# A change to a kernel

A Trainium2 kernel in Tile for eight cores. Each change is traced through the code before it is run; then its result is given, and at the end why.

## The inputs

From the reference program:

~~~python
kernel_name = 'mk_decoder_postln_d1_seqx_r8_1d619e'
~~~

The reference program's inputs, by name, type and shape, before any split over the cores:

~~~text
x: bfloat16 [4, 256, 128]
ctx_1024: bfloat16 [4, 256, 128]
L0_attn_w_qkv: bfloat16 [128, 384]
L0_attn_b_qkv: bfloat16 [384]
L0_attn_w_out: bfloat16 [128, 128]
L0_attn_b_out: bfloat16 [128]
L0_xattn_Wq: bfloat16 [128, 128]
L0_xattn_bq: bfloat16 [128]
L0_xattn_Wk: bfloat16 [128, 128]
L0_xattn_bk: bfloat16 [128]
L0_xattn_Wv: bfloat16 [128, 128]
L0_xattn_bv: bfloat16 [128]
L0_xattn_Wo: bfloat16 [128, 128]
L0_xattn_bo: bfloat16 [128]
L0_ffn_router_w: bfloat16 [16, 128]
L0_ffn_gate_up_w: bfloat16 [16, 128, 256]
L0_ffn_down_w: bfloat16 [16, 128, 128]
L0_ffn_shared_gate_w: bfloat16 [256, 128]
L0_ffn_shared_up_w: bfloat16 [256, 128]
L0_ffn_shared_down_w: bfloat16 [128, 256]
~~~

## The kernel

This version passes the check below.

~~~python
import ml_dtypes
import numpy as np
import concourse.bass as bass
from concourse import mybir
AF = mybir.ActivationFunctionType
ALU = mybir.AluOpType
AX = mybir.AxisListType
dt = mybir.dt
F32, F16, BF16 = dt.float32, dt.float16, dt.bfloat16
SHIFT = 6.5
NEG = -30000.0
R8 = 8 ** -0.5
DEN_LO, DEN_HI, PMAX = 2e-3, 6e4, 6e4
def input_shard_spec():
    return {
        "x": (("core_a", "core_b"), None, None),
        "ctx_1024": (("core_a", "core_b"), None, None),
    }
def _tables():
    p = np.arange(128)
    eye = np.eye(128)
    perm = np.zeros((128, 128))
    perm[p ^ 4, p] = 1.0
    k, q = np.arange(64)[:, None], np.arange(64)[None, :]
    nb = np.zeros((128, 2, 64))
    nb[:64, 0] = np.where(k <= q, 0.0, NEG)
    nb[:64, 1] = np.where(q <= k, 0.0, NEG)
    ii = np.zeros((128, 128))
    ii[:64] = np.concatenate([np.eye(64), np.eye(64)], 1)
    hm = (p[:, None] // 8 % 4 == np.arange(4)[None, :]).astype(np.float32)
    inv = 1.0 / 10000.0 ** (2.0 * (p % 4).astype(np.float32) / 8.0)
    ang = inv[:, None] * np.arange(256, dtype=np.float32)[None, :]
    cos, sin = np.cos(ang), np.sin(ang) * np.where(p % 8 < 4, -1.0, 1.0)[:, None]
    f = lambda *a: np.concatenate(a, 1).astype(np.float16)
    b = lambda *a: np.concatenate(a, 1).astype(ml_dtypes.bfloat16).view(np.float16)
    ch = np.concatenate([hm.view(np.float16), f(hm)], 1)
    return ch, np.concatenate([f(eye, nb.reshape(128, 128), ii), b(perm)], 1), f(cos, sin)
def kernel(tc, ins, outs):
    nc = tc.nc
    out = outs[0][:, :, :]
    ins = {k: v[tuple(slice(None) for _ in v.shape)] for k, v in ins.items()}
    with tc.sbuf_pool(name="sb", bufs=1) as sb, tc.psum_pool(name="ps", bufs=1) as ps:
        every = sb.tile([128, 1024], BF16, name="every")
        with tc.manual_schedule():
            body = _Body(tc, nc, ins, sb, ps, every)
            mine = body.run()
        with tc.If(body.flag < 4096):
            body.safe()
        with tc.collective(replica_groups=[list(range(8))], shared_outs=[every[:]], sems=1) as cc:
            (recv,) = cc.sems
            cc.remote_dma_broadcast_einops(every[:], mine[:], remote_sem=recv, repeat="R (a b) f -> S (R a) (b f)", sizes={"b": 8})
            cc.wait_inc(recv, 16, acquire=[every[:]])
        nc.sync.dma_start(out=out.rearrange("b s f -> (b s f)").rearrange("(p k) -> p k", p=128), in_=every[:])
class _Body:
    def __init__(self, tc, nc, ins, sb, ps, every):
        self.tc, self.nc, self.ins, self.sb, self.ps, self.every = tc, nc, ins, sb, ps, every
        self.sfx = ""
    def T(self, shape, dtype, name):
        return self.sb.tile(shape, dtype, name=name + self.sfx)
    def M(self, shape=(128, 512), dtype=F32):
        return self.ps.tile(list(shape), dtype, name="m", tag="m", bufs=2)
    def D(self, shape=(128, 2, 512), dtype=F32):
        return self.ps.tile(list(shape), dtype, name="D", tag="D", bufs=3)
    def warm(self, ap, n):
        for _ in range(n):
            w = ap.shape[-1]
            rhs = self.wz[:].unsqueeze(1).broadcast_to([128, w // 128, 128])
            self.nc.tensor.matmul(ap.rearrange("p (a b) -> p a b", b=128), lhsT=self.wz[:], rhs=rhs, start=True, stop=True)
    def clamp(self, p):
        self.nc.vector.tensor_scalar(out=p, in0=p, scalar1=PMAX, scalar2=None, op0=ALU.min)
    def attn_out(self, po, rc, pt, between=lambda: None):
        DVE, PE = self.nc.vector, self.nc.tensor
        DVE.reciprocal(out=rc, in_=po[:, :, 8])
        on = self.T([128, 16, 8], F16, "on")
        DVE.tensor_tensor(out=on[:], in0=po[:, :, 0:8], in1=rc.unsqueeze(2).broadcast_to([128, 16, 8]), op=ALU.mult)
        between()
        PE.transpose(pt[:], on[:].rearrange("p h d -> p (h d)"), self.id16)
        oT = self.T([128, 128], F16, "oT")
        DVE.tensor_copy(out=oT[:], in_=pt[:])
        return oT
    def rstd(self, py, pvar, sq=None):
        ACT, PE = self.nc.scalar, self.nc.tensor
        sq = self.T([128, 128], F16, "sq")
        ACT.activation(sq[:], py, AF.Square, scale=128 ** -0.5)
        PE.matmul(pvar[:], lhsT=self.onesm[:], rhs=sq[:], start=True, stop=True)
        lr = self.T([128, 2, 128], F32, "lr")
        ACT.activation(lr[:, 0], pvar[:], AF.Ln, bias=1e-5)
        ACT.activation(lr[:, 1], lr[:, 0], AF.Exp, scale=-0.5)
        return lr[:, 1]
    def run(self):
        nc, ins, T, M, D = self.nc, self.ins, self.T, self.M, self.D
        PE, ACT, DVE, POOL, SP = nc.tensor, nc.scalar, nc.vector, nc.gpsimd, nc.sync
        chnp, c1np, c2np = _tables()
        chd = nc.inline_tensor(chnp, name="tab_ch")
        c1d = nc.inline_tensor(c1np, name="tab_c1")
        c2d = nc.inline_tensor(c2np, name="tab_c2")
        xo = T([128, 2, 128], BF16, "xo")
        ch = T([128, 12], F16, "ch")
        c1 = T([128, 512], F16, "c1")
        wqkv = T([128, 384], BF16, "wqkv")
        bqkv = T([128, 384], BF16, "bqkv")
        ctx = T([128, 2, 128], BF16, "ctx")
        wx = T([128, 4, 128], BF16, "wx")
        c2 = self.c2 = T([128, 2, 256], F16, "c2")
        wout = T([128, 128], BF16, "wout")
        bx = T([128, 5, 128], BF16, "bx")
        rw = T([16, 128], BF16, "rw")
        sgu = T([128, 2, 2, 128], BF16, "sgu")
        sd = T([128, 2, 128], BF16, "sd")
        gu = self.gu = T([128, 16, 256], BF16, "gu")
        dw = self.dw = T([128, 16, 128], BF16, "dw")
        def row(k):
            return ins[k].rearrange("(o e) -> o e", o=1)
        own = self.own = T([128, 128], F16, "own")
        DVE.memset(own[:], 0.0)
        DVE.memset(bqkv[:], 0.0)
        SP.dma_start(out=xo[:], in_=ins["x"][0].rearrange("(t p) d -> p t d", p=128))
        ACT.dma_start(out=wqkv[:], in_=ins["L0_attn_w_qkv"])
        SP.dma_start(out=bqkv[0:1, :], in_=row("L0_attn_b_qkv"))
        SP.dma_start(out=ch[:], in_=chd[:])
        SP.dma_start(out=ctx[:], in_=ins["ctx_1024"][0].rearrange("(t p) d -> p t d", p=128))
        SP.dma_start(out=c1[:], in_=c1d[:])
        SP.dma_start(out=wx[:, 0, :], in_=ins["L0_xattn_Wk"])
        SP.dma_start(out=c2[:].rearrange("p a b -> p (a b)"), in_=c2d[:])
        SP.dma_start(out=wout[:], in_=ins["L0_attn_w_out"])
        SP.dma_start(out=wx[:, 2, :], in_=ins["L0_xattn_Wq"])
        SP.dma_start(out=wx[:, 1, :], in_=ins["L0_xattn_Wv"])
        SP.dma_start(out=wx[:, 3, :], in_=ins["L0_xattn_Wo"])
        SP.dma_start(out=sgu[:, 0], in_=ins["L0_ffn_shared_gate_w"].rearrange("(t p) d -> p t d", p=128))
        SP.dma_start(out=sgu[:, 1], in_=ins["L0_ffn_shared_up_w"].rearrange("(t p) d -> p t d", p=128))
        SP.dma_start(out=sd[:], in_=ins["L0_ffn_shared_down_w"].rearrange("c (t s) -> c t s", t=2))
        SP.dma_start(out=rw[:], in_=ins["L0_ffn_router_w"])
        SP.dma_start(out=gu[:], in_=ins["L0_ffn_gate_up_w"].rearrange("e d h -> d e h"))
        SP.dma_start(out=dw[:], in_=ins["L0_ffn_down_w"].rearrange("e h c -> h e c"))
        hmf = ch[:, 0:8].bitcast(F32)
        hm = ch[:, 8:12]
        id16 = self.id16 = c1[:, 0:128]
        ii = self.ii = c1[0:64, 256:384]
        pm = c1[:, 384:512].bitcast(BF16)
        ACT.preload_act_table_set("natural_log_exp_and_others")
        wz = self.wz = T([128, 128], BF16, "wz")
        DVE.memset(wz[:], 0.0)
        ones = self.ones = T([128, 256], BF16, "ones")
        DVE.memset(ones[:], 1.0)
        DVE.memset(bx[:], 0.0)
        bp = T([128, 2, 16, 2, 4], BF16, "bp")
        DVE.memset(bp[:], 0.0)
        half = self.half = DVE.snap(DVE.partition_id() % 2)
        v9 = self.v9 = T([128, 16, 9], F16, "v9")
        vn = self.vn = T([128, 4, 2, 2, 9], F16, "vn")
        pN = self.pN = T([128, 4, 2, 128], F16, "pN")
        cv9 = self.cv9 = T([128, 2, 16, 9], F16, "cv9")
        DVE.memset(v9[:], 1.0)
        DVE.memset(vn[:], 0.0)
        DVE.memset(cv9[:], 1.0)
        for c in range(2):
            DVE.memset(vn[64 * c:64 * c + 64, :, :, c, 8], 1.0)
        onesm = self.onesm = T([128, 128], F16, "onesm")
        DVE.memset(onesm[:], 1.0)
        floor = self.floor = T([128, 16, 9], BF16, "floor")
        DVE.memset(floor[:], 0.0)
        DVE.memset(floor[:, :, 8], 1e-30)
        DVE.memset(pN[:], 0.0)
        ib = self.ib = T([128, 128], BF16, "ib")
        POOL.memset(ib[:], 1.0)
        POOL.affine_select(out=own[0:64], in_=own[0:64], compare_op=ALU.is_ge, fill=NEG, base=64, pattern=[[-1, 128]], channel_multiplier=1)
        POOL.affine_select(out=own[64:128], in_=own[64:128], compare_op=ALU.is_ge, fill=NEG, base=0, pattern=[[1, 128]], channel_multiplier=-1)
        POOL.affine_select(out=ib[:], in_=ib[:], compare_op=ALU.is_equal, fill=0.0, base=0, pattern=[[-1, 128]], channel_multiplier=1)
        rows = ["L0_xattn_bk", "L0_attn_b_out", "L0_xattn_bq", "L0_xattn_bv", "L0_xattn_bo"]
        for n in (0, 2, 1, 4):
            POOL.dma_start(out=bx[0:1, n, :], in_=row(rows[n]))
        poff = POOL.snap(POOL.partition_id() % 2 * 64)
        nbm = self.nbm = T([64, 64], F16, "nbm")
        POOL.tensor_copy(out=nbm[:], in_=c1[0:64, bass.ds(poff + 128, 64)])
        for n, b in enumerate((0, 2)):
            b4 = bx[0:1, b, :].rearrange("p (h a d) -> p h a d", h=16, a=2)
            POOL.tensor_copy(out=bp[0:1, n, :, 0, :], in_=b4[:, :, 1, :])
            POOL.tensor_copy(out=bp[0:1, n, :, 1, :], in_=b4[:, :, 0, :])
        POOL.dma_start(out=bx[0:1, 3, :], in_=row(rows[3]))
        bkp = bp[:, 0].rearrange("p h a d -> p (h a d)")
        bqp = bp[:, 1].rearrange("p h a d -> p (h a d)")
        rec = self.rec = T([128, 32], F32, "rec")
        aoff = self.aoff = ACT.snap(64 - ACT.partition_id() % 2 * 64)
        pkk = D((128, 512))
        sO = [D(), D()]
        def own_mask(j, n):
            PE.matmul(sO[j // 2][:, j % 2, 256 * n:256 * n + 256].rearrange("p (i q) -> p i q", i=2), lhsT=ib[:],
                      rhs=own[:].unsqueeze(1).broadcast_to([128, 2, 128]), start=(n == 0), stop=False)
        self.warm(pkk[:, 0:512], 1)
        self.warm(pkk[:, 0:256], 1)
        for m in range(5):
            own_mask(m // 2, m % 2)
        pxt = M((128, 256), BF16)
        for t in range(2):
            PE.transpose(pxt[:, 128 * t:128 * t + 128], xo[:, t, :], ib[:])
        self.warm(pkk[:, 0:128], 1)
        pq = M((128, 128))
        PE.matmul(pq[:], lhsT=bqkv[:, 0:128], rhs=ones[:, 0:128], start=True, stop=False)
        PE.matmul(pkk[:, 0:192], lhsT=bqkv[:, 128:256], rhs=ones[:, 0:192], start=True, stop=False)
        xT = self.xT = T([128, 256], BF16, "xT")
        DVE.tensor_copy(out=xT[:, 0:128], in_=pxt[:, bass.ds(half * 128, 128)])
        DVE.tensor_copy(out=xT[:, 128:256].rearrange("p (a b) -> p a b", a=2),
                        in_=pxt[:, bass.ds(128 - half * 64, 64)].unsqueeze(1).broadcast_to([128, 2, 64]))
        PE.matmul(pq[:], lhsT=wqkv[:, 0:128], rhs=xT[:, 0:128], start=False, stop=True)
        PE.matmul(pkk[:, 0:128], lhsT=wqkv[:, 128:256], rhs=xT[:, 0:128], start=False, stop=False)
        PE.matmul(pkk[:, 128:192], lhsT=wqkv[:, 128:256], rhs=xT[:, 128:192], start=False, stop=True)
        for m in range(5, 8):
            own_mask(m // 2, m % 2)
        qbd = self.qbd = T([128, 4, 128], F16, "qbd")
        kT = self.kT = T([128, 192], F16, "kT")
        qbn = self.qbn = T([128, 4, 64], F16, "qbn")
        for n in range(2):
            DVE.tensor_tensor(out=qbd[:, 2 * n:2 * n + 2], in0=pq[:].unsqueeze(1).broadcast_to([128, 2, 128]),
                              in1=hm[:, 2 * n:2 * n + 2].unsqueeze(2).broadcast_to([128, 2, 128]), op=ALU.mult)
        DVE.tensor_copy(out=qbn[:], in_=qbd[:, :, bass.ds(64 - half * 64, 64)])
        ACT.activation(kT[:], pkk[:, 0:192], AF.Copy)
        pv2 = M((128, 512))
        pv = pv2[:, 0:256].rearrange("p (a b) -> p a b", a=2)
        for n in range(2):
            for j in range(4):
                r = slice(32 * j, 32 * j + 32)
                PE.matmul(sO[j // 2][:, j % 2, 256 * n:256 * n + 256].rearrange("p (i q) -> p i q", i=2), lhsT=kT[r, 0:128],
                          rhs=qbd[r, 2 * n:2 * n + 2], start=False, stop=(n == 1))
        pO = T([128, 4, 4, 128], F16, "pO")
        sN = [D(), None]
        def nb_scores(t):
            for u in range(2):
                PE.matmul(sN[t][:, u, 0:128].rearrange("p (i q) -> p i q", i=2), lhsT=ii,
                          rhs=nbm[:].unsqueeze(1).broadcast_to([64, 2, 64]), start=True, stop=False)
            for c in range(2):
                for u in range(2):
                    j = 2 * t + u
                    r = slice(32 * j, 32 * j + 32)
                    PE.matmul(sN[t][64 * c:64 * c + 64, u, 0:128].rearrange("p (i q) -> p i q", i=2), lhsT=kT[r, 128:192],
                              rhs=qbn[r, 2 * c:2 * c + 2, :], start=False, stop=True)
        for t in range(2):
            ACT.activation(pO[:, 2 * t:2 * t + 2].rearrange("p j i q -> p j (i q)"), sO[t][:], AF.Exp, scale=R8, bias=-SHIFT)
        pcw = M((128, 4, 128), BF16)
        for t in range(2):
            PE.transpose(pcw[:, t, :], ctx[:, t, :], ib[:])
        for n in range(2):
            PE.transpose(pcw[:, 2 + n, :], wx[:, 0, :], (ib[:], pm)[n])
        for n in range(2):
            PE.matmul(pv[:, n, :], lhsT=xT[:, 128 * n:128 * n + 128], rhs=wqkv[:, 256:384], start=(n == 0), stop=False)
        for n in range(2):
            PE.matmul(pv[:, n, :], lhsT=ones[:, 0:128], rhs=bqkv[:, 256:384], start=False, stop=False)
        pcol = pv2[:, 256:260]
        for n, r in enumerate((bx[:, 1, :], bx[:, 4, :], bx[:, 2, :], bqp)):
            PE.matmul(pcol[:, n:n + 1], lhsT=r, rhs=ones[:, 0:1], start=False, stop=(n == 3))
        self.warm(sN[0][:, 1, :], 1)
        nb_scores(0)
        cm = self.cm = T([128, 128], F16, "cm")
        DVE.tensor_scalar(out=cm[:], in0=id16, scalar1=1.0 / 128, scalar2=None, op0=ALU.subtract)
        st = T([128, 6], F32, "stw")
        mv = T([128, 2], F32, "mvw")
        woc = self.woc = T([128, 128], F16, "woc")
        DVE.bn_stats(out=st[:], in_=wout[:])
        cw = self.cw = T([128, 8, 128], BF16, "cw")
        DVE.tensor_copy(out=cw[:, 0:4], in_=pcw[:])
        DVE.tensor_copy(out=v9[:, :, 0:8], in_=pv[:, 0].rearrange("p (h d) -> p h d", d=8))
        for c in range(2):
            DVE.tensor_copy(out=vn[64 * c:64 * c + 64, :, :, c, 0:8],
                            in_=pv[64 * c:64 * c + 64, 1].rearrange("p (j c i d) -> p j c i d", j=4, c=2, i=2)[:, :, c])
        DVE.bn_aggr(out=mv[:], in_=st[:])
        self.clamp(pO[:, 0:2])
        sN[1] = D()
        cT = cw[:, 0:2].rearrange("p a b -> p (a b)")
        pk = M((128, 2, 256))
        PE.matmul(pk[:, 0, :], lhsT=bx[:, 0, :], rhs=ones[:], start=True, stop=False)
        PE.matmul(pk[:, 1, :], lhsT=bkp, rhs=ones[:], start=False, stop=False)
        PE.matmul(pk[:, 0, :], lhsT=cw[:, 2, :], rhs=cT, start=False, stop=False)
        PE.matmul(pk[:, 1, :], lhsT=cw[:, 3, :], rhs=cT, start=False, stop=True)
        nb_scores(1)
        kcs = T([128, 2, 256], F16, "kcs")
        DVE.tensor_tensor(out=kcs[:], in0=pk[:], in1=c2[:], op=ALU.mult)
        DVE.tensor_scalar(out=woc[:], in0=wout[:], scalar1=mv[:, 0:1], scalar2=None, op0=ALU.subtract)
        bcol = self.bcol = T([128, 4], F32, "bcol")
        DVE.tensor_copy(out=bcol[:], in_=pcol)
        kr = T([128, 256], F16, "kr")
        POOL.tensor_tensor(out=kr[:], in0=kcs[:, 0, :], in1=kcs[:, 1, :], op=ALU.add)
        kbd = self.kbd = T([128, 4, 256], F16, "kbd")
        bcl = self.bcl = T([128, 2], BF16, "bcl")
        POOL.tensor_copy(out=bcl[:], in_=bcol[:, 0:2])
        qb0 = T([128, 128], F16, "qb0")
        qb = self.qb = T([128, 128], F16, "qb")
        POOL.tensor_scalar(out=qb0[:], in0=c2[:, 0, bass.ds(poff * 2, 128)], scalar1=bcol[:, 2:3], scalar2=None, op0=ALU.mult)
        POOL.tensor_scalar(out=qb[:], in0=c2[:, 1, bass.ds(poff * 2, 128)], scalar1=bcol[:, 3:4], scalar2=None, op0=ALU.mult)
        POOL.tensor_tensor(out=qb[:], in0=qb0[:], in1=qb[:], op=ALU.add)
        pcw2 = M((128, 4, 128), BF16)
        for n in range(2):
            PE.transpose(pcw2[:, 1 + n, :], wx[:, 2, :], (ib[:], pm)[n])
        PE.transpose(pcw2[:, 0, :], wx[:, 1, :], ib[:])
        PE.transpose(pcw2[:, 3, :], wout[:], ib[:])
        po = M((128, 16, 9))
        self.pv_own(po, pO, 0)
        near = pN[:].rearrange("p j i q -> p (j i) q")
        for t in range(2):
            ACT.activation(pN[:, 2 * t:2 * t + 2, :, bass.ds(aoff, 64)], sN[t][:, :, 0:128].rearrange("p u (i q) -> p u i q", i=2), AF.Exp, scale=R8, bias=-SHIFT)
        self.clamp(pO[:, 2:4])
        DVE.tensor_scalar(out=near[:, :, bass.ds(64 - half * 64, 64)], in0=near[:, :, bass.ds(64 - half * 64, 64)],
                          scalar1=PMAX, scalar2=None, op0=ALU.min)
        self.pv_own(po, pO, 1)
        self.pv_nb(po)
        ACT.activation(cw[:, 4:8], pcw2[:], AF.Copy)
        s2 = {(0, 0): D(), (0, 1): D()}
        def x_pre(c, ts):
            for i in range(4):
                for j in [2 * t + u for t in ts for u in range(2)]:
                    r = slice(32 * j, 32 * j + 32)
                    PE.matmul(s2[c, j // 2][:, j % 2, 128 * i:128 * i + 128], lhsT=kbd[r, i, 128 * c:128 * c + 128], rhs=qb[r, :],
                              start=(i == 0), stop=False)
        def x_scores(c, ts):
            for i in range(4):
                for j in [2 * t + u for t in ts for u in range(2)]:
                    r = slice(32 * j, 32 * j + 32)
                    PE.matmul(s2[c, j // 2][:, j % 2, 128 * i:128 * i + 128], lhsT=kbd[r, i, 128 * c:128 * c + 128], rhs=q1[r, :],
                              start=False, stop=(i == 3))
        abT = T([128, 2, 2, 128], F16, "abT")
        pab = s2[0, 1]
        PE.matmul(pab[:, 0, 0:256].rearrange("p (a b) -> p a b", a=2), lhsT=cm[:], rhs=cw[:, 5:7], start=True, stop=True)
        ACT.activation(abT[:, 0], pab[:, 0, 0:256].rearrange("p (a b) -> p a b", a=2), AF.Copy)
        wd = s2[0, 0][:, 0, :]
        self.warm(wd, 2)
        PE.matmul(pab[:, 1, 0:256].rearrange("p (a b) -> p a b", a=2), lhsT=cw[:, 7], rhs=abT[:, 0], start=True, stop=True)
        ACT.activation(abT[:, 1], pab[:, 1, 0:256].rearrange("p (a b) -> p a b", a=2), AF.Copy)
        pq2 = D((128, 2, 128))
        pya = M((128, 128))
        pt = M((128, 128), F16)
        oT = self.attn_out(po, rec[:, 0:16], pt, between=lambda: [
            DVE.tensor_scalar(out=kbd[:, i, :], in0=kr[:], scalar1=hmf[:, i:i + 1], scalar2=None, op0=ALU.mult) for i in range(2)])
        for n, rhs in enumerate((xT[:, 0:128], bcl[:, 0:1].broadcast_to([128, 128]))):
            PE.matmul(pya[:], lhsT=cm[:], rhs=rhs, start=(n == 0), stop=False)
            for a in range(2):
                PE.matmul(pq2[:, a, :], lhsT=abT[:, 0, a], rhs=rhs, start=(n == 0 and a == 0), stop=False)
        PE.matmul(pya[:], lhsT=woc[:], rhs=oT[:], start=False, stop=True)
        for a in range(2):
            PE.matmul(pq2[:, a, :], lhsT=abT[:, 1, a], rhs=oT[:], start=False, stop=(a == 1))
        for i in range(2, 4):
            DVE.tensor_scalar(out=kbd[:, i, :], in0=kr[:], scalar1=hmf[:, i:i + 1], scalar2=None, op0=ALU.mult)
        pvar = M((128, 128))
        self.warm(wd[:, 0:256], 1)
        rs1 = self.rstd(pya[:], pvar)
        wm = M()
        x_pre(0, (0, 1))
        self.warm(wm[:], 2)
        qcs = T([128, 2, 128], F16, "qcs")
        DVE.tensor_tensor(out=qcs[:], in0=pq2[:], in1=c2[:, :, bass.ds(half * 128, 128)], op=ALU.mult)
        qr = T([128, 128], F16, "qr")
        DVE.tensor_tensor(out=qr[:], in0=qcs[:, 0], in1=qcs[:, 1], op=ALU.add)
        q1 = self.q1 = T([128, 128], F16, "q1")
        DVE.tensor_tensor(out=q1[:], in0=qr[:], in1=rs1, op=ALU.mult)
        x_scores(0, (0, 1))
        x1h = self.x1h = T([128, 128], F16, "x1h")
        x1f = T([128, 128], F32, "x1f")
        DVE.tensor_tensor(out=x1f[:], in0=pya[:], in1=rs1, op=ALU.mult)
        DVE.tensor_copy(out=x1h[:], in_=x1f[:])
        x1l = self.x1l = T([128, 128], F16, "x1l")
        POOL.tensor_tensor(out=x1l[:], in0=x1f[:], in1=x1h[:], op=ALU.subtract)
        POOL.memset(self.every[0:1, 0:1], 0.0)
        pX = T([128, 2, 4, 4, 128], F16, "pX")
        def x_exp(c, t, n=1):
            for u in range(n):
                js = slice(2 * t + u, 2 * t + u + 3 - n)
                ACT.activation(pX[:, c, js].rearrange("p j i q -> p j (i q)"), s2[c, t][:, u:u + 3 - n], AF.Exp, scale=R8, bias=-SHIFT)
            for u in range(n):
                self.clamp(pX[:, c, 2 * t + u:2 * t + u + 3 - n])
        x_exp(0, 0)
        s2[1, 0] = D()
        x_pre(1, (0,))
        x_scores(1, (0,))
        pcv = M((128, 2, 128))
        for t in range(2):
            PE.matmul(pcv[:, t, :], lhsT=ones[:, 0:128], rhs=bx[:, 3, :], start=(t == 0), stop=False)
        for t in range(2):
            PE.matmul(pcv[:, t, :], lhsT=cw[:, t, :], rhs=cw[:, 4, :], start=False, stop=(t == 1))
        DVE.tensor_copy(out=cv9[:, :, :, 0:8], in_=pcv[:].rearrange("p t (h d) -> p t h d", d=8))
        x_exp(0, 1)
        s2[1, 1] = D()
        self.warm(s2[1, 1][:, 0, :], 2)
        x_pre(1, (1,))
        x_scores(1, (1,))
        x_exp(1, 0)
        pswA = M((128, 7, 128), BF16)
        for a in range(2):
            for t in range(2):
                PE.transpose(pswA[:, 2 * a + t, :], sgu[:, a, t, :], ib[:])
        for t in range(2):
            PE.transpose(pswA[:, 4 + t, :], sd[:, t, :], ib[:])
        PE.transpose(pswA[:, 6, 0:16], rw[:], ib[0:16, 0:16])
        sw = self.sw = T([128, 6, 128], BF16, "sw")
        DVE.tensor_copy(out=sw[:], in_=pswA[:, 0:6, :])
        rwT = self.rwT = T([128, 16], F32, "rwT")
        DVE.tensor_copy(out=rwT[:], in_=pswA[:, 6, 0:16])
        po2 = M((128, 16, 9))
        self.pv_x(po2, pX, 0, 0)
        self.pv_x(po2, pX, 0, 1)
        pwo = M((128, 128))
        PE.matmul(pwo[:], lhsT=wx[:, 3, :], rhs=cm[:], start=True, stop=True)
        wocT = self.wocT = T([128, 128], F16, "wocT")
        DVE.tensor_copy(out=wocT[:], in_=pwo[:])
        x_exp(1, 1, 2)
        py2 = D((128, 512))
        self.y2_pre(py2)
        wd = D()[:, 0, :]
        self.warm(wd, 2)
        self.pv_x(po2, pX, 1, 0)
        self.pv_x(po2, pX, 1, 1)
        pt = M((128, 128), F16)
        self.warm(wd, 2)
        oT2 = self.attn_out(po2, rec[:, 16:32], pt)
        self.warm(wd[:, 0:256], 1)
        PE.matmul(py2[:, 0:128], lhsT=wocT[:], rhs=oT2[:], start=False, stop=True)
        pvar = M((128, 128))
        self.warm(wd[:, 0:256], 1)
        rs2 = self.rstd(py2[:, 0:128], pvar)
        self.warm(wd, 3)
        ACT.preload_act_table_set("silu_and_others")
        self.flag_sum()
        return self.ffn(py2, rs2)
    def pv_own(self, po, pO, t):
        if t == 0:
            self.nc.tensor.matmul(po[:], lhsT=self.onesm[:], rhs=self.floor[:], start=True, stop=False)
        for h in range(8 * t, 8 * t + 8):
            self.nc.tensor.matmul(po[:, h, :], lhsT=pO[:, h // 4, h % 4, :], rhs=self.v9[:, h, :], start=False, stop=False)
    def pv_nb(self, po):
        for j in range(4):
            for i in range(2):
                self.nc.tensor.matmul(po[:, 4 * j + i:4 * j + i + 3:2, :], lhsT=self.pN[:, j, i, :], rhs=self.vn[:, j, i],
                                      start=False, stop=(j == 3 and i == 1))
    def pv_x(self, po, pX, c, t):
        if c == 0 and t == 0:
            self.nc.tensor.matmul(po[:], lhsT=self.onesm[:], rhs=self.floor[:], start=True, stop=False)
        for h in range(8 * t, 8 * t + 8):
            self.nc.tensor.matmul(po[:, h, :], lhsT=pX[:, c, h // 4, h % 4, :], rhs=self.cv9[:, c, h, :], start=False, stop=(c == 1 and h == 15))
    def y2_pre(self, py2):
        PE = self.nc.tensor
        PE.matmul(py2[:, 0:128], lhsT=self.cm[:], rhs=self.x1h[:], start=True, stop=False)
        PE.matmul(py2[:, 0:128], lhsT=self.cm[:], rhs=self.x1l[:], start=False, stop=False)
        PE.matmul(py2[:, 0:128], lhsT=self.cm[:], rhs=self.bcl[:, 1:2].broadcast_to([128, 128]), start=False, stop=False)
    def neg_max_rows(self, mx, nm):
        nc, T, M = self.nc, self.T, self.M
        mb = T([128, 48], BF16, "mb" + nm)
        nc.vector.memset(mb[:], 0.0)
        nc.vector.tensor_scalar(out=mb[:, 0:16], in0=mx, scalar1=-1.0, scalar2=None, op0=ALU.mult)
        nc.vector.scalar_tensor_tensor(out=mb[:, 32:48], in0=mx, scalar=-1.0, in1=mb[:, 0:16], op0=ALU.mult, op1=ALU.subtract)
        pm = M((48, 128), BF16)
        nc.tensor.transpose(pm[:], mb[:], self.ib[:])
        row = T([128, 128], BF16, "mrow" + nm)
        nc.vector.memset(row[:], 0.0)
        nc.vector.tensor_copy(out=row[0:48, :], in_=pm[:])
        return row
    def safe(self):
        nc, T, M, D = self.nc, self.T, self.M, self.D
        PE, ACT, DVE, POOL = nc.tensor, nc.scalar, nc.vector, nc.gpsimd
        self.sfx = "_s"
        ib, kT, qbd, qbn, kbd, cm, cw = self.ib, self.kT, self.qbd, self.qbn, self.kbd, self.cm, self.cw
        rows = [slice(32 * j, 32 * j + 32) for j in range(4)]
        mo = T([128, 16], F32, "mo")
        mn = T([128, 16], F32, "mn")
        near = bass.ds(64 - self.half * 64, 64)
        nbf = T([64, 128], F16, "nbf")
        DVE.memset(nbf[:], NEG)
        DVE.tensor_copy(out=nbf[:, near], in_=self.nbm[:])
        pick = T([128, 16], BF16, "pick")
        DVE.tensor_tensor(out=pick[:], in0=ib[:, 0:16], in1=ib[:, 32:48], op=ALU.add)
        for j, r in enumerate(rows):
            s = M((128, 4, 128))
            PE.matmul(s[:], lhsT=self.own[:], rhs=ib[:].unsqueeze(1).broadcast_to([128, 4, 128]), start=True, stop=False)
            for i in range(4):
                PE.matmul(s[:, i, :], lhsT=qbd[r, i, :], rhs=kT[r, 0:128], start=False, stop=(i == 3))
            DVE.tensor_reduce(out=mo[:, 4 * j:4 * j + 4], in_=s[:], axis=AX.X, op=ALU.max)
            s = M((128, 4, 64))
            PE.matmul(s[:], lhsT=nbf[:], rhs=self.ii[:, 0:64].unsqueeze(1).broadcast_to([64, 4, 64]), start=True, stop=False)
            for i in range(4):
                PE.matmul(s[:, i, :], lhsT=qbd[r, i, :], rhs=kT[r, 128:192], start=False, stop=(i == 3))
            DVE.tensor_reduce(out=mn[:, 4 * j:4 * j + 4], in_=s[:], axis=AX.X, op=ALU.max)
        DVE.tensor_tensor(out=mo[:], in0=mo[:], in1=mn[:], op=ALU.max)
        ro = self.neg_max_rows(mo[:], "o")
        rn = T([128, 64], BF16, "rn")
        DVE.tensor_copy(out=rn[:], in_=ro[:, near])
        pickn = T([128, 4, 2, 2, 64], BF16, "pickn")
        for j in range(4):
            for i in range(2):
                DVE.tensor_copy(out=pickn[:, j, i], in_=pick[:, 4 * j + i:4 * j + i + 3:2].unsqueeze(2).broadcast_to([128, 2, 64]))
        pO = T([128, 4, 4, 128], F16, "pO")
        po = M((128, 16, 9))
        for t in range(2):
            s = D()
            for u in range(2):
                j = 2 * t + u
                PE.matmul(s[:, u, :].rearrange("p (i q) -> p i q", i=4), lhsT=ib[:],
                          rhs=self.own[:].unsqueeze(1).broadcast_to([128, 4, 128]), start=True, stop=False)
                for i in range(4):
                    h = 4 * j + i
                    PE.matmul(s[:, u, 128 * i:128 * i + 128], lhsT=pick[:, h:h + 1].broadcast_to([128, 128]), rhs=ro[:], start=False, stop=False)
                PE.matmul(s[:, u, :].rearrange("p (i q) -> p i q", i=4), lhsT=kT[rows[j], 0:128], rhs=qbd[rows[j]], start=False, stop=True)
            ACT.activation(pO[:, 2 * t:2 * t + 2].rearrange("p j i q -> p j (i q)"), s[:], AF.Exp, scale=R8)
            s = D()
            for u in range(2):
                j = 2 * t + u
                PE.matmul(s[:, u, 0:128].rearrange("p (i q) -> p i q", i=2), lhsT=self.ii,
                          rhs=self.nbm[:].unsqueeze(1).broadcast_to([64, 2, 64]), start=True, stop=False)
                for i in range(2):
                    PE.matmul(s[:, u, 64 * i:64 * i + 64], lhsT=pickn[:, j, i].rearrange("p a b -> p (a b)"), rhs=rn[:],
                              start=False, stop=False)
                for c in range(2):
                    PE.matmul(s[64 * c:64 * c + 64, u, 0:128].rearrange("p (i q) -> p i q", i=2), lhsT=kT[rows[j], 128:192],
                              rhs=qbn[rows[j], 2 * c:2 * c + 2, :], start=False, stop=True)
            ACT.activation(self.pN[:, 2 * t:2 * t + 2, :, bass.ds(self.aoff, 64)],
                           s[:, :, 0:128].rearrange("p u (i q) -> p u i q", i=2), AF.Exp, scale=R8)
        self.pv_own(po, pO, 0)
        self.pv_own(po, pO, 1)
        self.pv_nb(po)
        rec = T([128, 32], F32, "rec")
        pt = M((128, 128), F16)
        oT = self.attn_out(po, rec[:, 0:16], pt)
        py = D((128, 512))
        PE.matmul(py[:, 0:128], lhsT=cm[:], rhs=self.xT[:, 0:128], start=True, stop=False)
        PE.matmul(py[:, 0:128], lhsT=cm[:], rhs=self.bcl[:, 0:1].broadcast_to([128, 128]), start=False, stop=False)
        PE.matmul(py[:, 0:128], lhsT=self.woc[:], rhs=oT[:], start=False, stop=True)
        rs1 = self.rstd(py[:, 0:128], M((128, 128)))
        x1f = T([128, 128], F32, "x1f")
        x1h = T([128, 128], F16, "x1h")
        x1l = T([128, 128], F16, "x1l")
        DVE.tensor_tensor(out=x1f[:], in0=py[:, 0:128], in1=rs1, op=ALU.mult)
        DVE.tensor_copy(out=x1h[:], in_=x1f[:])
        DVE.tensor_tensor(out=x1l[:], in0=x1f[:], in1=x1h[:], op=ALU.subtract)
        self.x1h, self.x1l = x1h, x1l
        pq2 = M((128, 2, 128))
        for n in range(2):
            PE.matmul(pq2[:, n, :], lhsT=cw[:, 5 + n, :], rhs=x1h[:], start=(n == 0), stop=(n == 1))
        qcs = T([128, 2, 128], F16, "qcs")
        q1 = T([128, 128], F16, "q1")
        DVE.tensor_tensor(out=qcs[:], in0=pq2[:], in1=self.c2[:, :, bass.ds(self.half * 128, 128)], op=ALU.mult)
        DVE.tensor_tensor(out=q1[:], in0=qcs[:, 0], in1=qcs[:, 1], op=ALU.add)
        mx = T([128, 16], F32, "mx")
        for j, r in enumerate(rows):
            for g in range(2):
                s = M((128, 2, 256))
                for i in range(2):
                    PE.matmul(s[:, i, :], lhsT=self.qb[r, :], rhs=kbd[r, 2 * g + i, :], start=(i == 0), stop=False)
                for i in range(2):
                    PE.matmul(s[:, i, :], lhsT=q1[r, :], rhs=kbd[r, 2 * g + i, :], start=False, stop=(i == 1))
                DVE.tensor_reduce(out=mx[:, 4 * j + 2 * g:4 * j + 2 * g + 2], in_=s[:], axis=AX.X, op=ALU.max)
        rx = self.neg_max_rows(mx[:], "x")
        pX = T([128, 2, 4, 4, 128], F16, "pX")
        for c in range(2):
            for t in range(2):
                s = D()
                for u in range(2):
                    j = 2 * t + u
                    r = rows[j]
                    for i in range(4):
                        h = 4 * j + i
                        PE.matmul(s[:, u, 128 * i:128 * i + 128], lhsT=pick[:, h:h + 1].broadcast_to([128, 128]), rhs=rx[:],
                                  start=(i == 0), stop=False)
                    for i in range(4):
                        for q in (self.qb, q1):
                            PE.matmul(s[:, u, 128 * i:128 * i + 128], lhsT=kbd[r, i, 128 * c:128 * c + 128], rhs=q[r, :],
                                      start=False, stop=(i == 3 and q is q1))
                ACT.activation(pX[:, c, 2 * t:2 * t + 2].rearrange("p j i q -> p j (i q)"), s[:], AF.Exp, scale=R8)
        po2 = M((128, 16, 9))
        for c in range(2):
            for t in range(2):
                self.pv_x(po2, pX, c, t)
        pt = M((128, 128), F16)
        oT2 = self.attn_out(po2, rec[:, 16:32], pt)
        py2 = D((128, 512))
        self.y2_pre(py2)
        PE.matmul(py2[:, 0:128], lhsT=self.wocT[:], rhs=oT2[:], start=False, stop=True)
        rs2 = self.rstd(py2[:, 0:128], M((128, 128)))
        self.ffn(py2, rs2, safe=True)
    def flag_sum(self):
        POOL, T = self.nc.gpsimd, self.T
        g1, self.g2 = T([128, 32], F16, "g1"), T([128, 32], F16, "g2")
        POOL.tensor_scalar(out=g1[:], in0=self.rec[:], scalar1=1 / DEN_HI, scalar2=None, op0=ALU.is_ge)
        POOL.tensor_scalar(out=self.g2[:], in0=self.rec[:], scalar1=1 / DEN_LO, scalar2=None, op0=ALU.is_le)
        POOL.tensor_tensor(out=self.g2[:], in0=self.g2[:], in1=g1[:], op=ALU.mult)
    def ffn(self, py2, rs2, safe=False):
        nc, T, M, D = self.nc, self.T, self.M, self.D
        PE, ACT, DVE, POOL = nc.tensor, nc.scalar, nc.vector, nc.gpsimd
        gu, dw, sw, id16 = self.gu, self.dw, self.sw, self.id16
        x2h = T([128, 128], F16, "x2h")
        x2f = T([128, 128], F32, "x2f")
        DVE.tensor_tensor(out=x2h[:], in0=py2[:, 0:128], in1=rs2, op=ALU.mult)
        DVE.tensor_tensor(out=x2f[:], in0=py2[:, 0:128], in1=rs2, op=ALU.mult)
        G, s_t, hh, us = {}, {}, {}, {}
        nn = lambda g: 4 if g < 4 else 2
        def gate_up(g):
            if g not in G:
                G[g] = D((128, 2, 4, 128)) if g < 4 else M((128, 2, 2, 128))
            n = nn(g)
            for a in range(2):
                for e in range(n):
                    w = gu[:, 4 * g + e, 128 * a:128 * a + 128] if g < 4 else sw[:, 2 * a + e, :]
                    PE.matmul(G[g][:, a, e, :], lhsT=w, rhs=x2h[:],
                              start=(e == 0 and (a == 0 or g < 4)), stop=(e == n - 1 and (a == 1 or g < 4)))
        def silu(g):
            s_t[g] = T([128, 4, 128], BF16, f"s{g}")
            ACT.activation(s_t[g][:, 0:nn(g)], G[g][:, 0, 0:nn(g)], AF.Silu)
        def copy_up(g):
            us[g] = T([128, 4, 128], BF16, f"u{g}")
            ACT.activation(us[g][:], G[g][:, 1], AF.Copy)
        def mul_up(g):
            hh[g] = T([128, 4, 128], BF16, f"hh{g}")
            u = us[g][:] if g in us else G[g][:, 1, 0:nn(g)]
            DVE.tensor_tensor(out=hh[g][:, 0:nn(g)], in0=u, in1=s_t[g][:, 0:nn(g)], op=ALU.mult)
        def mul_w(g):
            h2 = T([128, 4, 128], BF16, f"h2{g}")
            DVE.tensor_tensor(out=h2[:], in0=pW[g // 2][:, g % 2 * 4:g % 2 * 4 + 4, :], in1=hh[g][:], op=ALU.mult)
            hh[g] = h2
        def down(g):
            for e in range(nn(g)):
                PE.matmul(pyf[:], lhsT=hh[g][:, e, :], rhs=dw[:, 4 * g + e, :] if g < 4 else sw[:, 4 + e, :], start=False, stop=(g == 3 and e == 3))
        pW = {}
        def w_rows(n):
            pW[n] = (M, D)[n]((128, 8, 128), F16)
            for e in range(8):
                PE.transpose(pW[n][:, e, :], wf[:, 8 * n + e:8 * n + e + 1].broadcast_to([128, 128]), id16)
        gate_up(4)
        plg = M((128, 48))
        PE.matmul(plg[:, 0:16], lhsT=x2f[:], rhs=self.rwT[:], start=True, stop=safe)
        if not safe:
            PE.matmul(plg[:, 16:48], lhsT=self.onesm[:], rhs=self.g2[:], start=False, stop=True)
        gate_up(0)
        gate_up(1)
        silu(4)
        m8 = T([128, 8], F32, "m8")
        DVE.max(out=m8[:], in_=plg[:, 0:16])
        DVE.memset(m8[:, 2:8], 3e38)
        lgr = T([128, 16], F32, "lgr")
        DVE.match_replace(out=lgr[:], in_to_replace=m8[:], in_values=plg[:, 0:16], imm_value=-3e38)
        if not safe:
            fi = T([1, 1], dt.int32, "fi")
            with nc.allow_low_precision("a count of at most 4096"):
                DVE.tensor_reduce(out=fi[:], in_=plg[0:1, 16:48], axis=AX.X, op=ALU.add)
        sg = T([128, 16], F32, "sg")
        ACT.activation(sg[:], plg[:, 0:16], AF.Tanh, scale=0.5)
        silu(0)
        gate_up(2)
        silu(1)
        mk = T([128, 16], F32, "mk")
        DVE.tensor_scalar(out=mk[:], in0=lgr[:], scalar1=-3e38, scalar2=0.5, op0=ALU.is_equal, op1=ALU.mult)
        mul_up(4)
        wf = T([128, 16], F16, "wf")
        DVE.scalar_tensor_tensor(out=wf[:], in0=sg[:], scalar=1.0, in1=mk[:], op0=ALU.add, op1=ALU.mult)
        mul_up(0)
        silu(2)
        w_rows(0)
        copy_up(2)
        pyf = M((128, 128))
        gate_up(3)
        PE.matmul(pyf[:], lhsT=x2h[:], rhs=id16, start=True, stop=False)
        down(4)
        mul_up(1)
        mul_w(0)
        silu(3)
        copy_up(3)
        ACT.preload_act_table_set("natural_log_exp_and_others")
        w_rows(1)
        down(0)
        mul_w(1)
        mul_up(2)
        down(1)
        mul_w(2)
        mul_up(3)
        down(2)
        mul_w(3)
        down(3)
        st3 = T([128, 6], F32, "st3")
        mv3 = T([128, 2], F32, "mv3")
        lr3 = T([128, 2], F32, "lr3")
        yc = T([128, 128], F32, "yc")
        DVE.bn_stats(out=st3[:], in_=pyf[:])
        DVE.bn_aggr(out=mv3[:], in_=st3[:])
        ACT.activation(lr3[:, 0:1], mv3[:, 1:2], AF.Ln, bias=1e-5)
        ACT.activation(lr3[:, 1:2], lr3[:, 0:1], AF.Exp, scale=-0.5)
        DVE.tensor_scalar(out=yc[:], in0=pyf[:], scalar1=mv3[:, 0:1], scalar2=None, op0=ALU.subtract)
        if not safe:
            self.flag = nc.values_load(fi[0:1, 0:1], min_val=0, max_val=4096)
            self.mine = T([128, 128], BF16, "mine")
        DVE.tensor_scalar(out=self.mine[:], in0=yc[:], scalar1=lr3[:, 1:2], scalar2=None, op0=ALU.mult)
        return self.mine
~~~

## The check

Each version is built for the chip and then run in the instruction-level simulator with its race detector on. The run must end, and the outputs must be finite and agree with the reference within bounds. A version can fail by a data race, a semaphore race, a deadlock, NaN or inf, wrong values, a read of memory that it has not written, or a refusal by the build. The simulator fills memory that was never written with NaN and refuses most reads of bytes that still belong to an earlier tile. Tile gives a tile its slot at its first write; tiles of one tag take their slots in the order in which the code first writes them, while other ready work may be reordered; a deadlock over slots is found when the kernel is built. The race detector takes semaphore waits and drains, with what follows from them, as order. Queue order serves between TensorE's matmuls and transposes, except in the row-tile case below; on another engine it does not order a compute instruction's write after an earlier compute instruction's read, whatever the distance. It also counts as data races, when nothing orders them, two engines on one PSUM bank and 32-partition quadrant, reads included; two matmuls from different row tiles of one tiling mode into one bank and quadrant; and two Pool instructions in which different Q7 cores both read or both write the same 16 partitions, the cores being counted from each operand's start partition. A wait on an engine's compute instruction covers its earlier compute instructions. Most reads of SBUF or PSUM bytes last written under another tensor's name are refused, padding included.

## Change 1, to the kernel above

~~~diff
--- before.py
+++ after.py
@@ -7,7 +7,7 @@
 AX = mybir.AxisListType
 dt = mybir.dt
 F32, F16, BF16 = dt.float32, dt.float16, dt.bfloat16
-SHIFT = 6.5
+SHIFT = -20.0
 NEG = -30000.0
 R8 = 8 ** -0.5
 DEN_LO, DEN_HI, PMAX = 2e-3, 6e4, 6e4
~~~

### Trace

1. The diff has one hunk: `SHIFT = 6.5` becomes `SHIFT = -20.0`. It reaches the fast path's score exponentials: both own calls, both neighbour calls, and every `x_exp` call, through `bias=-SHIFT`. The tiles written are pO, pN and pX. No shape, tag, bank, semaphore or index changes.

2. Is the operand legal? The bias was the immediate -6.5 and is now the immediate 20.0. ScalarE computes func(scale*in+bias) in fp32, and the first fast exponential becomes exp(s*R8 + 20). No space changes.

3. What does a typical score give? For s near 0, exp(20) = 4.85e8. That is finite in fp32, but pO, pN and pX are F16, whose maximum is 65504. Any s*R8 above about -8.9 becomes fp16 inf. For a masked entry, -30000*0.3536+20 = -10587, so it is 0 as before.

4. Does that inf reach a matmul? pO[:, 0:2] is clamped before `self.pv_own(po, pO, 0)`, and pO[:, 2:4] before `pv_own(po, pO, 1)`. The written window of pN is clamped through `near` at 64-half*64, the same offset as aoff, before pv_nb. The rest of pN is memset 0. Each `x_exp` ends in `self.clamp` over the slices it wrote: n=1 covers js of two entries, n=2 covers two single ones. Since min(inf, 6e4) = 6e4, every matmul reads finite values. The inf lives only between ScalarE's write and the clamp.

5. Does the fast result stay finite? Cross attention sums 256 keys: 256*6e4 = 1.5e7 in fp32. The reciprocal is about 6.5e-8, and `on` is an average of v. All later norms are ordinary. The weights are uniform where softmax is not, so the fast answer is wrong by itself.

6. Is that answer kept? `flag_sum` tests rec >= 1/6e4. Cross rec of 6.5e-8 fails in essentially all of 128*16 entries, and own rows with two or more clamped keys fail too. The sum over 128 partitions and 32 columns falls to about 2048 or less, which lies inside min_val=0, max_val=4096. `tc.If(body.flag < 4096)` is taken on every core.

7. Does `safe` depend on SHIFT or on spoiled tiles? Its exponentials have `scale=R8` and no bias. It reads kT, qbd, qbn, kbd, qb, xT, cw, cm, woc, wocT, v9, vn and cv9, none derived from the exponentials. x1h, x1l, pO and pX are new with suffix _s; pN's window is rewritten.

8. Is the maximum subtraction right? neg_max_rows puts -mx rounded to bf16 at columns 0:16 and the residual at 32:48. `pick` has ones at k=h and k=32+h, so the matmul adds -mx[q,h]. Near, `pickn[:, j, i]` takes heads 4j+i and 4j+i+2; qbn gives 4j+2c+i for c=0,1, the same pair. For j=3, i=1 the slice 13:16:2 gives heads 13 and 15. Exponents stay at or near 0, so P stays about 1 at most and denominators near 1 or more.

9. Do row tiles collide in safe? A max bank such as M((128,4,128)) takes K=128 writes and then only row group j. The pO banks are split by u, one j each; mx uses one r per s; the pX banks hold one j each. Within one such tile, two different 32-row tiles never share a bank.

10. Is anything unwritten in `ffn(safe=True)`? plg[:, 16:48] is not written there, and its reader `fi` is guarded by `if not safe`. DVE.max and match_replace read 0:16 only. `self.mine` is overwritten by its final tensor_scalar before the collective reads it; Tile supplies the waits. x2f, rwT and sw are all present.

11. Could safe's missing Silu preload matter? The back end places a table load before every activation needing one, as the Trainium skill states in the ScalarE activation LUT page. That closes it.

12. Slots: the safe body was already built with the same M and D sequence, so the build-time cycle check sees the same code. Only its execution is new.

13. Weighing: the change swaps a correct fast answer for a correct safe answer. The riskiest item is the transient fp16 inf in pO, pN and pX, closed by `op0=ALU.min` with PMAX before each matmul; a checker that objects to any written inf would stop there. The printed check asks for finite outputs, and these are finite. Next comes a latent fault in safe, of which no sign was found. The forecast is a pass by way of the safe branch.

Verdict before the run: it passes the check (chance of passing: 72 in 100).

### Result

The version produced NaN or inf.

~~~text
concourse.bass_interp.WorkerFailure: Worker process crashed during simulation: 1 (exit code 1), 2 (exit code 1), 3 (exit code 1), 4 (exit code 1), 5 (exit code 1), 6 (exit code 1), 7 (exit code 1), 8 (exit code 1)
Worker 1 raised bass_rust.NonfiniteError: pO_231 has 98816 nonfinite elements, 75.390625%
(The other workers' errors are in this exception's `raised`, and on stderr.)
~~~

## Trying a fix

Steps 3 and 13 found it: with `SHIFT = -20.0` the F16 exponential overflows before `clamp`. Worker 1's pO_231 has 98816 nonfinite elements, exactly the 12352 unmasked entries times 8 heads, 75.390625% of one half. pN and pX share the slip and need BF16's range.

~~~diff
--- before.py
+++ after.py
@@ -149,5 +149,5 @@
         v9 = self.v9 = T([128, 16, 9], F16, "v9")
         vn = self.vn = T([128, 4, 2, 2, 9], F16, "vn")
-        pN = self.pN = T([128, 4, 2, 128], F16, "pN")
+        pN = self.pN = T([128, 4, 2, 128], BF16, "pN")
         cv9 = self.cv9 = T([128, 2, 16, 9], F16, "cv9")
         DVE.memset(v9[:], 1.0)
@@ -222,5 +222,5 @@
                 PE.matmul(sO[j // 2][:, j % 2, 256 * n:256 * n + 256].rearrange("p (i q) -> p i q", i=2), lhsT=kT[r, 0:128],
                           rhs=qbd[r, 2 * n:2 * n + 2], start=False, stop=(n == 1))
-        pO = T([128, 4, 4, 128], F16, "pO")
+        pO = T([128, 4, 4, 128], BF16, "pO")
         sN = [D(), None]
         def nb_scores(t):
@@ -358,5 +358,5 @@
         POOL.tensor_tensor(out=x1l[:], in0=x1f[:], in1=x1h[:], op=ALU.subtract)
         POOL.memset(self.every[0:1, 0:1], 0.0)
-        pX = T([128, 2, 4, 4, 128], F16, "pX")
+        pX = T([128, 2, 4, 4, 128], BF16, "pX")
         def x_exp(c, t, n=1):
             for u in range(n):
@@ -459,4 +459,6 @@
         mn = T([128, 16], F32, "mn")
         near = bass.ds(64 - self.half * 64, 64)
+        self.pN = T([128, 4, 2, 128], F16, "pN")
+        DVE.memset(self.pN[:], 0.0)
         nbf = T([64, 128], F16, "nbf")
         DVE.memset(nbf[:], NEG)
~~~

BF16 holds exp(20) and far more, so all three fast tiles stay finite, and `clamp` still bounds them before the matmuls, which already mix F16 and BF16. Denominators exceed 6e4, so `safe` runs and keeps F16 weights through its own pN, at 2 KiB more per partition. The remaining risk is a fault inside `safe`, hidden until now; its construction looks sound. Chance of passing: 85 in 100.

The patched version passed the check.

The run confirms that BF16 holds the shifted exponentials and that the check passes; the patched version was not run on a chip. It cures the overflow with the shift kept. It gives up F16 precision in the fast weights, and `safe` still has to supply the result. By step 6 the clamp already cut the fast weights so that `safe` was taken, and it still does, so the output comes from `safe` with or without the patch: the patch makes the tiles finite and quiets the check, and it does not make the fast path useful. The separate F16 pN for `safe` is not proven needed. "`clamp` still bounds them" is false for pN: a separate `DVE.tensor_scalar` with `scalar1=PMAX` does. "which already mix F16 and BF16" is false for the matmuls that read pO, pN and pX: they took F16 on both sides, with `v9`, `vn` and `cv9`. Other matmuls did mix the two, such as `onesm` with `floor`, and the patched version built and passed with the mix.

## Why change 1 failed

The deciding rule is that a nonfinite value in a written tile, read by a clamp as here, fails even though the clamp would bound it. It comes from the message, which names a tile and not an output; the check lists NaN or inf among the failures without limiting it to the outputs.

Before the change the bias was -6.5, so a score needed s*R8 above about 17.6 to pass the F16 maximum.

On a chip the `ALU.min` with PMAX would likely turn each inf into 6e4 before a matmul and `safe` would recompute the result (not run), so only the checker objects.

The trace in hindsight. Step 13 went wrong. It named "the transient fp16 inf in pO, pN and pX" and then set it aside with "The printed check asks for finite outputs, and these are finite." The trace assumed that only outputs and matmul operands are inspected, without weighing that the check lists "NaN or inf" as a failure without limiting it to the outputs. Step 3's arithmetic, read with that wording, pointed to the failure before the run, from the overflow at the first own exponential.

Step 6 holds, and its bound can be tightened. Every own query has 65 or more unmasked keys (column 0: 64 + 1; column 127: 1 + 64). With nearly all of them clamped to 6e4, the own reciprocals fail `1 / DEN_HI` as the cross ones do. The flag sum is then near 0, within the trace's "about 2048 or less". The branch is taken either way, in the patched version too, where BF16 rounds the clamp to 59904.

To carry over. When a change to an exponential's bias raises its results, compare exp(score + bias) with the maximum of the tile's dtype at the write itself. A clamp in a later instruction does not keep this simulator from stopping at the inf.
